# A change to a kernel

A Trainium2 kernel in Tile. Each change is traced through the code before it is run; then its result is given, and at the end why.

## The inputs

From the reference program:

~~~python
kernel_name = 'mk_macaron_d1_jaxref_r4_2dcbd9'
~~~

The reference program's inputs, by name, type and shape:

~~~text
L0_attn_x: float32 [8, 512, 512]
L0_attn_Wq: float32 [512, 1024]
L0_attn_Wk: float32 [512, 256]
L0_attn_Wv: float32 [512, 128]
L0_attn_Wo: float32 [512, 512]
L0_attn_lq1: float32 [16, 32]
L0_attn_lq2: float32 [16, 32]
L0_attn_lk1: float32 [16, 32]
L0_attn_lk2: float32 [16, 32]
L0_attn_rms_w: float32 [32]
L0_ffn_router_w: float32 [512, 16]
L0_ffn_router_b: float32 [16]
L0_ffn_expert_w: float32 [512, 512]
L0_ffn_expert_b: float32 [512]
~~~

## The kernel

This version passes the check below. Parts that the changes do not touch are left out, as marked.

~~~python
from contextlib import ExitStack
import concourse.bass as bass
import concourse.tile as tile
from concourse import mybir
from concourse._compat import with_exitstack
from concourse.masks import make_identity
F32 = mybir.dt.float32
I32 = mybir.dt.int32
AF = mybir.ActivationFunctionType
ALU = mybir.AluOpType
AX = mybir.AxisListType
PSUM = bass.MemoryType.PSUM
P = 128
B, S, E = 8, 512, 512
NT = B * S // P
TPB = S // P
EC = E // P
H, KVH, D = 16, 4, 32
R = H // KVH
NEXP = 16
TOPK = B * S // NEXP
LAM_INIT = 0.8 - 0.6 * 1.0
LN_EPS = 1e-5
RMS_EPS = 1e-8
BIG = 1e30
C_COSQ, C_SINQ, C_COSK, C_SINK = 0, S, 2 * S, 3 * S
C_SWAP = 4 * S
# ... lines 28 to 30 left out
C_ALL = C_SEG + B
@with_exitstack
def macaron_kernel(
    ctx: ExitStack,
    tc: tile.TileContext,
    x: bass.AP,
    wq: bass.AP,
    wk: bass.AP,
    wv: bass.AP,
    wo: bass.AP,
    lq1: bass.AP,
    lq2: bass.AP,
    lk1: bass.AP,
    lk2: bass.AP,
    rms_w: bass.AP,
    router_w: bass.AP,
    router_b: bass.AP,
    expert_w: bass.AP,
    expert_b: bass.AP,
    consts: bass.AP,
    out: bass.AP,
):
    nc = tc.nc
    xt = x.rearrange("b (i p) e -> b p i e", p=P)
    outt = out.rearrange("b (i p) e -> b p i e", p=P)
    keep = ctx.enter_context(tc.tile_pool(name="keep", bufs=1))
    x_sb = [keep.tile([P, TPB, E], F32, name=f"x{b}", tag=f"x{b}") for b in range(B)]
    for b in range(B):
        (nc.sync if b % 2 == 0 else nc.scalar).dma_start(x_sb[b], xt[b])
    rw_sb = keep.tile([P, EC, NEXP], F32, name="rw_sb")
    rb_sb = keep.tile([P, NEXP], F32, name="rb_sb")
    nc.gpsimd.dma_start(rw_sb, router_w.rearrange("(c p) n -> p c n", p=P))
    nc.gpsimd.dma_start(rb_sb, router_b.partition_broadcast(P))
    cst = keep.tile([P, C_BLK - C_COSK], F32, name="cst")
    nc.gpsimd.dma_start(cst, consts[:, C_COSK:C_BLK])
    cosk, sink = cst[:, :S], cst[:, S : 2 * S]
    swap = cst[:, C_SWAP - C_COSK : C_SWAP - C_COSK + P]
    ident = keep.tile([P, P], F32, name="ident")
    make_identity(nc, ident)
    mpos = keep.tile([P, S], F32, name="mpos")
    nc.gpsimd.memset(mpos, 0.0)
    nc.gpsimd.affine_select(
        out=mpos, in_=mpos, compare_op=ALU.is_ge, fill=BIG, base=S - P, pattern=[[-1, S]],
        channel_multiplier=1,
    )
    hsum = keep.tile([P, 4], F32, name="hsum")
    nc.gpsimd.memset(hsum, 1.0 / D)
    for base, mult in ((0, 1), (D - 1, -1)):
        nc.gpsimd.affine_select(
# ... lines 80 to 87 stand in the diff
    wk_sb = keep.tile([P, EC, 2 * KVH * D], F32, name="wk_sb")
    wv_sb = keep.tile([P, EC, KVH * D], F32, name="wv_sb")
    wo_sb = keep.tile([P, 2, 2, E], F32, name="wo_sb")
    nc.gpsimd.dma_start(wk_sb, wk.rearrange("(c p) n -> p c n", p=P))
    nc.gpsimd.dma_start(wv_sb, wv.rearrange("(c p) n -> p c n", p=P))
    nc.gpsimd.dma_start(wq_sb, wq.rearrange("(c p) n -> p c n", p=P))
    wo_v = wo.rearrange("(rh rl gp par d) n -> par rh d gp rl n", rh=2, rl=2, gp=2, par=2)
    for par in range(2):
        for rh in range(2):
            p0 = (2 * par + rh) * D
            for gp in range(2):
                nc.sync.dma_start(wo_sb[p0 : p0 + D, gp], wo_v[par, rh, :, gp])
    rms_sb = keep.tile([P, 1], F32, name="rms_sb")
    for g in range(KVH):
        nc.gpsimd.dma_start(rms_sb[g * D : (g + 1) * D, :], rms_w.rearrange("(d o) -> d o", o=1))
    neglam = keep.tile([P, H], F32, name="neglam")
    with tc.tile_pool(name="prep", bufs=1) as prep:
        sums = []
        for n, (a, c) in enumerate(((lq1, lk1), (lq2, lk2))):
            ta = prep.tile([P, H, D], F32, name=f"lqt{n}", tag=f"lqt{n}")
            tb = prep.tile([P, H, D], F32, name=f"lkt{n}", tag=f"lkt{n}")
            nc.gpsimd.dma_start(ta, a.partition_broadcast(P))
            nc.gpsimd.dma_start(tb, c.partition_broadcast(P))
            nc.vector.tensor_mul(ta, ta, tb)
            s = prep.tile([P, H], F32, name=f"lsum{n}", tag=f"lsum{n}")
            nc.vector.tensor_reduce(s, ta, AX.X, ALU.add)
            nc.scalar.activation(s, s, AF.Exp)
            sums.append(s)
        nc.vector.tensor_sub(neglam, sums[1], sums[0])
        nc.vector.tensor_scalar_add(neglam, neglam, -LAM_INIT)
        nc.vector.tensor_scalar(rms_sb, rms_sb, 1.0 - LAM_INIT, None, ALU.mult)
        wo_f = wo_sb.rearrange("p a b n -> p (a b n)")
        nc.vector.tensor_scalar(wo_f, wo_f, rms_sb, None, ALU.mult)
    def layernorm_stats(pool, b, tag):
        mv = pool.tile([P, TPB, 2], F32, name=f"mv_{tag}", tag="mv")
        for i in range(TPB):
            st = pool.tile([P, 6], F32, name=f"st_{tag}_{i}", tag="st")
            nc.vector.bn_stats(st, x_sb[b][:, i, :])
            nc.vector.bn_aggr(mv[:, i, :], st)
        rstd = pool.tile([P, TPB], F32, name=f"rstd_{tag}", tag="rstd")
        nc.scalar.activation(rstd, mv[:, :, 1], AF.Sqrt, bias=ln_eps)
        nc.vector.reciprocal(rstd, rstd)
        return mv, rstd
    def ffn(f: int, last: bool):
        with tc.tile_pool(name=f"ffn_y{f}", bufs=1) as yp, tc.tile_pool(
            name=f"ffn_w{f}", bufs=2
        ) as wp, tc.tile_pool(name=f"ffn_t{f}", bufs=2, space=PSUM) as pt, tc.tile_pool(
            name=f"ffn_p{f}", bufs=3, space=PSUM
        ) as py, tc.tile_pool(name=f"ffn_1{f}", bufs=1, space=PSUM) as p1:
            we_sb = yp.tile([P, EC, E], F32, name=f"we{f}", tag="we")
            eb_sb = yp.tile([P, E], F32, name=f"eb{f}", tag="eb")
# ... lines 139 to 143 left out
            seg = sel[:, C_SEG - C_BLK : C_SEG - C_BLK + B]
            y_sb = [yp.tile([P, TPB, E], F32, name=f"y{f}_{b}", tag=f"y{b}") for b in range(B)]
            lg = p1.tile([P, NT, NEXP], F32, name=f"lg{f}", tag="lg")
            for b in range(B):
                mv, rstd = layernorm_stats(wp, b, f"f{f}_{b}")
                for i in range(TPB):
                    n = b * TPB + i
                    xn = wp.tile([P, E], F32, name=f"xn{f}_{n}", tag="xn")
                    nc.vector.tensor_scalar(
                        xn, x_sb[b][:, i, :], mv[:, i, 0:1], rstd[:, i : i + 1],
                        ALU.subtract, ALU.mult,
                    )
                    tp = pt.tile([P, EC, P], F32, name=f"tp{f}_{n}", tag="tp")
                    for c in range(EC):
                        nc.tensor.transpose(tp[:, c, :], xn[:, c * P : (c + 1) * P], ident)
                    xnT = wp.tile([P, EC, P], F32, name=f"xnT{f}_{n}", tag="xnT")
                    nc.scalar.copy(xnT, tp)
                    yps = py.tile([P, E], F32, name=f"yps{f}_{n}", tag="yps")
                    for c in range(EC):
                        nc.tensor.matmul(
                            lg[:, n, :], xnT[:, c, :], rw_sb[:, c, :],
                            start=(c == 0), stop=(c == EC - 1),
                        )
                    for c in range(EC):
                        nc.tensor.matmul(
                            yps, xnT[:, c, :], we_sb[:, c, :],
                            start=(c == 0), stop=(c == EC - 1),
# ... lines 171 to 173 left out
            nc.vector.tensor_tensor(
                l_sb, lg, rb_sb.unsqueeze(1).to_broadcast([P, NT, NEXP]), ALU.add
# ... lines 176 to 181 left out
            nc.scalar.activation(l_sb, l_sb, AF.Exp)
            sm = yp.tile([P, NT], F32, name=f"sm{f}", tag="sm")
            nc.vector.tensor_reduce(sm, l_sb, AX.X, ALU.add)
            nc.vector.reciprocal(sm, sm)
            pr = yp.tile([P, TPB, B, NEXP], F32, name=f"pr{f}", tag="pr")
            nc.vector.tensor_tensor(
                pr.rearrange("p i b n -> p b i n"),
                l_sb.rearrange("p (b i) n -> p b i n", i=TPB),
                sm.rearrange("p (b i) -> p b i", i=TPB).unsqueeze(3).to_broadcast(
                    [P, B, TPB, NEXP]
                ),
                ALU.mult,
            )
            tp = pt.tile([P, TPB, P], F32, name=f"tps{f}", tag="tp")
            for i in range(TPB):
                nc.tensor.transpose(
                    tp[:, i, :], pr[:, i].rearrange("p b n -> p (b n)"), ident
                )
            st = yp.tile([P, S], F32, name=f"sT{f}", tag="sT")
            nc.vector.tensor_copy(st, tp.rearrange("p i t -> p (i t)"))
            thr = yp.tile([P, 1], I32, name=f"thr{f}", tag="thr")
            nc.vector.memset(thr, 0)
            gt = yp.tile([P, S], F32, name=f"gt{f}", tag="gt")
            for bit in range(29, -1, -1):
                cand = wp.tile([P, 1], I32, name=f"cand{f}_{bit}", tag="cand")
                nc.vector.tensor_scalar(cand, thr, 1 << bit, None, ALU.bitwise_or)
                cnt = wp.tile([P, 1], F32, name=f"cnt{f}_{bit}", tag="cnt")
                nc.vector.tensor_scalar(
                    gt, st, cand.bitcast(F32), None, ALU.is_ge, ALU.add, accum_out=cnt
                )
                tot = p1.tile([P, 1], F32, name=f"tot{f}_{bit}", tag="tot")
                nc.tensor.matmul(tot, blk, cnt, start=True, stop=True)
                ge = wp.tile([P, 1], I32, name=f"ge{f}_{bit}", tag="ge")
                nc.vector.tensor_scalar(ge, tot, TOPK - 0.5, None, ALU.is_ge)
                nc.vector.scalar_tensor_tensor(
                    thr, ge, bit, thr, ALU.logical_shift_left, ALU.bitwise_or
                )
            tf = thr.bitcast(F32)
            cg = yp.tile([P, 1], F32, name=f"cg{f}", tag="cg")
            ce = yp.tile([P, 1], F32, name=f"ce{f}", tag="ce")
            eq = yp.tile([P, S], F32, name=f"eq{f}", tag="eq")
            nc.vector.tensor_scalar(gt, st, tf, None, ALU.is_gt, ALU.add, accum_out=cg)
            nc.vector.tensor_scalar(eq, st, tf, None, ALU.is_equal, ALU.add, accum_out=ce)
            tot = p1.tile([P, 1], F32, name=f"tote{f}", tag="tot")
            nc.tensor.matmul(tot, blk, cg, start=True, stop=False)
            nc.tensor.matmul(tot, low, ce, start=False, stop=True)
            need = yp.tile([P, 1], F32, name=f"need{f}", tag="need")
            nc.vector.tensor_scalar(need, tot, -1.0, float(TOPK), ALU.mult, ALU.add)
            rank = yp.tile([P, S], F32, name=f"rank{f}", tag="rank")
            nc.vector.tensor_tensor_scan(rank, eq, eq, 0.0, ALU.add, ALU.max)
            nc.vector.scalar_tensor_tensor(eq, rank, need, eq, ALU.is_le, ALU.mult)
            nc.vector.tensor_add(gt, gt, eq)
            nc.vector.tensor_mul(gt, gt, st)
            cps = p1.tile([P, TPB, B], F32, name=f"cps{f}", tag="tot")
            for i in range(TPB):
                nc.tensor.matmul(
                    cps[:, i, :], gt[:, i * P : (i + 1) * P], seg, start=True, stop=True
                )
            wt = yp.tile([P, TPB, B], F32, name=f"wt{f}", tag="wt")
            nc.vector.tensor_scalar(wt, cps, 0.5, None, ALU.mult)
            for b in range(B):
                for i in range(TPB):
                    nc.vector.scalar_tensor_tensor(
                        x_sb[b][:, i, :], y_sb[b][:, i, :], wt[:, i, b : b + 1],
                        x_sb[b][:, i, :], ALU.mult, ALU.add,
                    )
                if last:
                    (nc.sync if b % 2 == 0 else nc.scalar).dma_start(outt[b], x_sb[b])
    def attention():
        with tc.tile_pool(name="at", bufs=2) as ap, tc.tile_pool(
            name="at_sc", bufs=1, space=PSUM
        ) as psc, tc.tile_pool(name="at_t", bufs=1, space=PSUM) as pt, tc.tile_pool(
            name="at_m", bufs=2, space=PSUM
        ) as pm, tc.manual_schedule():
# ... lines 256 to 410 stand in the diff
                u["sc"] = [
                    psc.tile([P, S], F32, name=f"sc{u['id']}_{j}", tag=f"sc{j}")
                    for j in range(4)
                ]
                for r in range(nr):
                    for j in range(4):
                        nc.tensor.matmul(
                            u["sc"][j][:, r * n : (r + 1) * n],
                            kq[1 + r0 + r][j * D : (j + 1) * D, i * P : (i + 1) * P],
                            kq[0][j * D : (j + 1) * D, :n], start=True, stop=True,
                        )
            def energies(u, js):
                n, nr = u["n"], u["nr"]
                if js[0] == 0:
                    u["e"] = ap.tile([P, 4, S], F32, name=f"e{u['id']}", tag="e")
                    u["nb"] = ap.tile([P, 4 * R], F32, name=f"nb{u['id']}", tag="nb")
                    u["z"] = ap.tile([P, 4 * R], F32, name=f"z{u['id']}", tag="z")
                for j in js:
                    for r in range(nr):
                        c = j * nr + r
                        nc.vector.tensor_tensor_reduce(
                            out=u["e"][:, j, r * n : (r + 1) * n],
                            in0=u["sc"][j][:, r * n : (r + 1) * n], in1=mpos[:, S - n :],
                            scale=1.0, scalar=3e38, op0=ALU.add, op1=ALU.min,
                            accum_out=u["nb"][:, c : c + 1],
                        )
            def exps(u):
                n, nr = u["n"], u["nr"]
                for j in range(4):
                    for r in range(nr):
                        c = j * nr + r
                        e = u["e"][:, j, r * n : (r + 1) * n]
                        nc.scalar.activation(
                            e, e, AF.Exp, bias=u["nb"][:, c : c + 1], scale=-1.0,
                            accum_out=u["z"][:, c : c + 1],
                        )
            def factors(u):
# ... lines 448 to 462 stand in the diff
                        c = j * nr + r
                        e = u["e"][:, j, r * n : (r + 1) * n]
                        nc.gpsimd.tensor_scalar(
                            e, e, u["rz"][:, c : c + 1], zl[:, par, r : r + 1], ALU.mult, ALU.mult
                        )
                    ed = u["e"][:, j, : nr * n].rearrange("p (r n) -> p r n", r=nr)[:, :, n - P :]
                    nc.gpsimd.affine_select(
                        out=ed, in_=ed, compare_op=ALU.is_ge, fill=-BIG, base=0,
                        pattern=[[0, nr], [-1, P]], channel_multiplier=1,
                    )
            def difference(u):
                n, nr = u["n"], u["nr"]
                u["t"] = ap.tile([P, 2, S], F32, name=f"t{u['id']}", tag="t")
                u["nm"] = ap.tile([P, 2, R], F32, name=f"nm{u['id']}", tag="nm")
                for par in range(2):
                    for r in range(nr):
                        s = slice(r * n, (r + 1) * n)
                        nc.vector.tensor_tensor_reduce(
                            out=u["t"][:, par, s], in0=u["e"][:, 2 * par, s],
                            in1=u["e"][:, 2 * par + 1, s],
                            scale=u["nrz"][:, par, r : r + 1], scalar=3e38,
                            op0=ALU.add, op1=ALU.min, accum_out=u["nm"][:, par, r : r + 1],
                        )
            def exps2(u):
                n, nr, gp, i = u["n"], u["nr"], u["gp"], u["i"]
                z2 = u["st"]["z2"]
                for par in range(2):
                    for r in range(nr):
                        rr = u["r0"] + r
                        col = i * H + (gp * 2 + rr % 2) * 4 + par * 2 + rr // 2
                        t = u["t"][:, par, r * n : (r + 1) * n]
                        nc.scalar.activation(
                            t, t, AF.Exp, bias=u["nm"][:, par, r : r + 1], scale=-1.0,
                            accum_out=z2[:, col : col + 1],
                        )
            def turn_pe(u):
                n, nr, i = u["n"], u["nr"], u["i"]
                if u["r0"] == 0:
                    u["grp"]["eT"] = ap.tile(
                        [P, 2, i + 1, R, P], F32, name=f"eT{u['id']}", tag=f"eT{i % 2}", bufs=1
                    )
                u["tp"] = [
                    pt.tile([P, S], F32, name=f"tp{u['id']}_{par}", tag=f"tp{par}")
                    for par in range(2)
                ]
                for par in range(2):
                    for c in range(i + 1):
                        for r in range(nr):
                            o = (c * nr + r) * P
                            nc.tensor.transpose(
                                u["tp"][par][:, o : o + P],
                                u["t"][:, par, r * n + c * P : r * n + (c + 1) * P], ident,
                            )
            def turn_copy(u, par):
                nr, r0, i = u["nr"], u["r0"], u["i"]
                o = u["grp"]["eT"][:, par, :, r0 : r0 + nr, :]
# ... lines 519 to 525 stand in the diff
            def values_pe(u):
                i, gp = u["i"], u["gp"]
                eT, v = u["grp"]["eT"], u["st"]["v"]
                av = misc(f"av{u['id']}")
                u["av"] = av
                for c in range(i + 1):
                    for par in range(2):
                        g = 2 * gp + par
                        for rh in range(2):
                            p0 = (2 * par + rh) * D
                            nc.tensor.matmul(
                                av[p0 : p0 + D, : 2 * P], v[:, c, g * D : (g + 1) * D],
                                eT[:, par, c, 2 * rh : 2 * rh + 2, :].rearrange(
                                    "p r t -> p (r t)"
                                ),
                                start=(c == 0), stop=(c == i), tile_position=(0, p0),
                            )
            def values_out(u):
                gp, i = u["gp"], u["i"]
                if gp == 0:
                    u["st"]["aT"][i] = ap.tile([P, 4, P], F32, name=f"aT{u['id']}",
                                               tag=f"aT{i}", bufs=1)
                nc.vector.tensor_copy(
# ... lines 549 to 570 stand in the diff
                        for r0 in range(0, R, nr):
# ... lines 572 to 706 stand in the diff
_OUT = ((B, S, E), "float32")
def _constants():
    import numpy as np
    c = np.zeros((P, C_ALL), np.float32)
    p = np.arange(P)
    theta = (1.0 / np.float32(10000.0) ** (np.arange(0, 2 * D, 2, dtype=np.float32) / np.float32(2 * D))).astype(np.float32)
    ang = np.arange(S, dtype=np.float32)[None, :] * theta[(p % (2 * D)) // 2][:, None]
    cos, sin = np.cos(ang), np.sin(ang)
    sin = np.where(p % 2 == 0, -1.0, 1.0)[:, None].astype(np.float32) * sin
    neg = np.float32(-1.0 / np.sqrt(D))
    c[:, C_COSQ : C_COSQ + S], c[:, C_SINQ : C_SINQ + S] = neg * cos, neg * sin
    c[:, C_COSK : C_COSK + S], c[:, C_SINK : C_SINK + S] = cos, sin
    c[p, C_SWAP + (p ^ 1)] = 1.0
    same = p[:, None] % NEXP == p[None, :] % NEXP
    c[:, C_BLK : C_BLK + P] = same
    c[:, C_LOW : C_LOW + P] = same & (p[:, None] // NEXP < p[None, :] // NEXP)
    c[p, C_SEG + p // NEXP] = 1.0
    return c
def kernel(**inputs):
    import numpy as np
    import concourse.bacc as bacc
    from concourse.bass_utils import run_bass_kernel_spmd
    a = {n: np.asarray(v) for n, v in inputs.items()}
    wq = a["L0_attn_Wq"].reshape(E, 2, 2, R, 2 * D).transpose(0, 1, 3, 2, 4).reshape(E, 2 * H * D)
    wo = a["L0_attn_Wo"].reshape(KVH, R, D, E).transpose(1, 0, 2, 3).reshape(E, E)
    arrays = {
        "x": a["L0_attn_x"],
        "wq": wq,
        "wk": a["L0_attn_Wk"],
        "wv": a["L0_attn_Wv"],
        "wo": wo,
        "lq1": a["L0_attn_lq1"],
        "lq2": a["L0_attn_lq2"],
        "lk1": a["L0_attn_lk1"],
        "lk2": a["L0_attn_lk2"],
        "rms_w": a["L0_attn_rms_w"],
        "router_w": a["L0_ffn_router_w"],
        "router_b": a["L0_ffn_router_b"],
        "expert_w": a["L0_ffn_expert_w"],
        "expert_b": a["L0_ffn_expert_b"],
        "consts": _constants(),
    }
    arrays = {f"in_{n}_dram": np.ascontiguousarray(v) for n, v in arrays.items()}
    nc = bacc.Bacc("TRN2", target_bir_lowering=False, num_devices=1)
    args = [
        nc.dram_tensor(n, v.shape, mybir.dt.from_np(v.dtype), kind="ExternalInput").ap()
        for n, v in arrays.items()
    ]
    args.append(
# ... lines 756 to 761 left out
~~~

## The check

Each version is built for the chip and then run in the instruction-level simulator with its race detector on. The run must end, and the outputs must be finite and agree with the reference within bounds. A version can fail by a data race, a semaphore race, a deadlock, NaN or inf, wrong values, a read of memory that it has not written, or a refusal by the build. The simulator fills memory that was never written with NaN and refuses most reads of bytes that still belong to an earlier tile. Tile gives a tile its slot at its first write; tiles of one tag take their slots in the order in which the code first writes them, while other ready work may be reordered; a deadlock over slots is found when the kernel is built.

## Change 1, to the kernel above

~~~diff
--- before.py
+++ after.py
@@ -80,8 +80,6 @@
             out=hsum, in_=hsum, compare_op=ALU.is_ge, fill=0.0, base=base,
             pattern=[[-D * mult, 4]], channel_multiplier=mult,
         )
-    mhalf = keep.tile([P, 2 * H], F32, name="mhalf")
-    nc.gpsimd.memset(mhalf, -0.5)
     ln_eps = keep.tile([P, 1], F32, name="ln_eps")
     nc.gpsimd.memset(ln_eps, LN_EPS)
     wq_sb = keep.tile([P, EC, 2 * H * D], F32, name="wq_sb")
@@ -256,155 +254,158 @@
             QSCALE = -1.0 / float(D) ** 0.5
             def misc(name):
                 return pm.tile([P, S], F32, name=name, tag="m")
-            def norm_chain(b, st):
-                st["mv"] = ap.tile([P, TPB, 2], F32, name=f"mv{b}", tag="mv")
+            def norm_steps(at, b, st):
+                mv = ap.tile([P, TPB, 2], F32, name=f"mv{b}", tag="mv")
                 rstd = ap.tile([P, TPB], F32, name=f"rstd{b}", tag="rstd")
                 nmr = ap.tile([P, TPB], F32, name=f"nmr{b}", tag="nmr")
-                st["hT"] = ap.tile([P, EC, S], F32, name=f"hT{b}", tag="hT", bufs=1)
-                mv = st["mv"]
+                hs, ps = {}, {}
                 def stats(i):
                     s6 = ap.tile([P, 6], F32, name=f"s6_{b}_{i}", tag="s6")
                     nc.vector.bn_stats(s6, x_sb[b][:, i, :])
                     nc.vector.bn_aggr(mv[:, i, :], s6)
                 def scale():
-                    nc.gpsimd.tensor_scalar(rstd, mv[:, :, 1], LN_EPS, None, ALU.add)
-                    nc.gpsimd.tensor_tensor(rstd, rstd, mhalf[:, :TPB], ALU.pow)
-                    nc.gpsimd.tensor_tensor(nmr, mv[:, :, 0], rstd, ALU.mult)
-                    nc.gpsimd.tensor_scalar(nmr, nmr, -1.0, None, ALU.mult)
-                hs = {}
+                    nc.scalar.activation(rstd, mv[:, :, 1], AF.Ln, bias=ln_eps)
+                    nc.scalar.activation(rstd, rstd, AF.Exp, scale=-0.5)
                 def apply(i):
-                    hs[i] = ap.tile([P, E], F32, name=f"h{b}_{i}", tag="h", bufs=1)
+                    if i == 0:
+                        nc.gpsimd.tensor_tensor(nmr, mv[:, :, 0], rstd, ALU.mult)
+                        nc.gpsimd.tensor_scalar(nmr, nmr, -1.0, None, ALU.mult)
+                    hs[i] = ap.tile([P, E], F32, name=f"h{b}_{i}", tag="sq")
                     nc.gpsimd.tensor_scalar(
                         hs[i], x_sb[b][:, i, :], rstd[:, i : i + 1], nmr[:, i : i + 1],
                         ALU.mult, ALU.add,
                     )
-                ps = {}
-                def turn_pe(i):
+                def turn(i):
                     ps[i] = misc(f"htp{b}_{i}")
                     for c in range(EC):
                         nc.tensor.transpose(
                             ps[i][:, c * P : (c + 1) * P], hs[i][:, c * P : (c + 1) * P], ident
                         )
-                def turn_act(i):
+                def put(i):
+                    if i == 0:
+                        st["hT"] = ap.tile([P, EC, S], F32, name=f"hT{b}", tag="hT", bufs=1)
                     nc.scalar.copy(
                         st["hT"][:, :, i * P : (i + 1) * P],
                         ps[i].rearrange("p (c t) -> p c t", c=EC),
                     )
                 for i in range(TPB):
-                    yield dict(DVE=lambda i=i: stats(i), cost=0.8)
-                yield dict(POOL=lambda: (scale(), apply(0)), cost=1.0)
-                for i in range(TPB):
-                    yield dict(
-                        PE=lambda i=i: turn_pe(i), ACT=lambda i=i: turn_act(i),
-                        POOL=(lambda i=i: apply(i + 1)) if i + 1 < TPB else None, cost=1.0,
-                    )
-            def value_chain(b, st):
-                v = ap.tile([P, TPB, KVH * D], F32, name=f"v{b}", tag="v")
-                st["v"] = v
-                ps = {}
+                    at(0 + i, "dve", lambda i=i: stats(i))
+                    at(6 + i, "pool", lambda i=i: apply(i))
+                    at(7 + i, "short", lambda i=i: turn(i))
+                    at(7 + i, "act mid", lambda i=i: put(i))
+                at(4, "act", scale)
+            def value_steps(at, o, b, st):
+                t = {}
                 def pe(h):
-                    ps[h] = misc(f"vps{b}_{h}")
-                    for ii in range(2):
-                        i = 2 * h + ii
+                    if h == 0:
+                        t["ps"] = misc(f"vps{b}")
+                    for i in (2 * h, 2 * h + 1):
                         for c in range(EC):
                             nc.tensor.matmul(
-                                ps[h][:, ii * P : (ii + 1) * P],
+                                t["ps"][:, i * P : (i + 1) * P],
                                 st["hT"][:, c, i * P : (i + 1) * P], wv_sb[:, c, :],
                                 start=(c == 0), stop=(c == EC - 1),
                             )
-                def act(h):
-                    nc.scalar.copy(
-                        v[:, 2 * h : 2 * h + 2, :].rearrange("p i d -> p (i d)"),
-                        ps[h][:, : 2 * P],
-                    )
-                for h in range(2):
-                    yield dict(PE=lambda h=h: pe(h), ACT=lambda h=h: act(h), cost=2.0)
-            def rope_chain(b, gp, n, st):
+                def act():
+                    st["v"] = ap.tile([P, TPB, KVH * D], F32, name=f"v{b}", tag="v")
+                    nc.scalar.copy(st["v"].rearrange("p i d -> p (i d)"), t["ps"])
+                at(o, "long 1", lambda: pe(0))
+                at(o, "long 2", lambda: pe(1))
+                at(o, "act", act)
+            def rope_steps(at, o, b, gp, n, st, early=False):
                 name = f"r{b}_{gp}_{n}"
                 c0 = gp * P if n == 0 else (gp * R + n - 1) * P
                 w = wk_sb if n == 0 else wq_sb
                 t = {}
-                def a_pe():
-                    t["ps"] = misc(f"{name}_ps")
-                    for c in range(EC):
+                def pe(h):
+                    if h == 0:
+                        t["ps"] = misc(f"{name}_ps")
+                    for c in (2 * h, 2 * h + 1):
                         nc.tensor.matmul(
                             t["ps"], w[:, c, c0 : c0 + P], st["hT"][:, c, :],
                             start=(c == 0), stop=(c == EC - 1),
                         )
-                def a_act():
+                def act():
                     t["raw"] = ap.tile([P, S], F32, name=f"{name}_raw", tag="raw")
                     nc.scalar.activation(
                         t["raw"], t["ps"], AF.Copy, scale=1.0 if n == 0 else QSCALE
                     )
-                def b_pe():
-                    t["sw"] = misc(f"{name}_sw")
-                    nc.tensor.matmul(t["sw"], swap, t["raw"], start=True, stop=True)
-                def b_pool():
-                    t["rc"] = ap.tile([P, S], F32, name=f"{name}_rc", tag="rc")
-                    nc.gpsimd.tensor_mul(t["rc"], t["raw"], cosk)
-                def b_dve():
-                    o = ap.tile([P, S], F32, name=name, tag=f"kq{n}")
-                    st["kq"][gp][n] = o
-                    nc.vector.tensor_mul(o, t["sw"], sink)
-                def c_dve():
-                    o = st["kq"][gp][n]
-                    nc.vector.tensor_add(o, o, t["rc"])
-                yield dict(PE=a_pe, ACT=a_act, cost=3.5)
-                yield dict(PE=b_pe, POOL=b_pool, DVE=b_dve, cost=1.2)
-                yield dict(DVE=c_dve, cost=0.6)
-            def finish_chain(b, i, st):
+                    t["sw"] = ap.tile([P, S], F32, name=f"{name}_sw", tag="sw")
+                    to = t["sw"].rearrange("(h two) t -> two h t", two=2)
+                    of = t["raw"].rearrange("(h two) t -> two h t", two=2)
+                    for two in range(2):
+                        nc.sync.dma_start(to[two], of[1 - two])
+                def pool():
+                    nc.gpsimd.tensor_mul(t["sw"], t["sw"], sink)
+                    nc.gpsimd.tensor_mul(t["raw"], t["raw"], cosk)
+                def dve():
+                    out = ap.tile([P, S], F32, name=name, tag=f"kq{n}")
+                    st["kq"][gp][n] = out
+                    nc.vector.tensor_add(out, t["raw"], t["sw"])
+                at(o, "long 1", lambda: pe(0))
+                at(o, "long 1" if early else "long 2", lambda: pe(1))
+                at(o, "act mid" if early else "act", act)
+                at(o if early else o + 1, "pool end" if early else "pool", pool)
+                at(o + 1 + (not early), "dve", dve)
+            def finish_steps(at, os, b, i, st):
                 name = f"f{b}_{i}"
                 t = {}
-                def a_pool():
-                    aT = st["aT"][i]
-                    t["sq"] = ap.tile([P, 4, P], F32, name=f"{name}_sq", tag="sq", bufs=1)
-                    nc.gpsimd.tensor_mul(t["sq"], aT, aT)
+                def square():
+                    t["sq"] = ap.tile([P, 4, P], F32, name=f"{name}_sq", tag="sq")
+                    nc.gpsimd.tensor_mul(t["sq"], st["aT"][i], st["aT"][i])
                     t["u"] = ap.tile([P, H], F32, name=f"{name}_u", tag="u")
                     z2 = st["z2"][:, i * H : (i + 1) * H]
                     nc.gpsimd.tensor_tensor(t["u"], z2, z2, ALU.mult)
-                def b_pe():
+                def sums():
                     t["ss"] = misc(f"{name}_ss")
                     for c in range(4):
                         nc.tensor.matmul(
                             t["ss"][:, c * 4 : (c + 1) * 4], t["sq"][:, c, :], hsum,
                             start=True, stop=True,
                         )
-                def b_dve():
+                def add_eps():
                     nc.vector.scalar_tensor_tensor(
                         t["u"], t["u"], RMS_EPS, t["ss"][:, :H], ALU.mult, ALU.add
                     )
-                def b_pool():
-                    nc.gpsimd.tensor_tensor(t["u"], t["u"], mhalf[:, :H], ALU.pow)
-                    t["ux"] = ap.tile([P, 4, P], F32, name=f"{name}_ux", tag="sq", bufs=1)
+                def root():
+                    nc.scalar.activation(t["u"], t["u"], AF.Ln)
+                    nc.scalar.activation(t["u"], t["u"], AF.Exp, scale=-0.5)
+                def spread():
+                    t["ux"] = ap.tile([P, 4, P], F32, name=f"{name}_ux", tag="sq")
                     nc.gpsimd.tensor_copy(
                         t["ux"].rearrange("p c (h d) -> p (c h) d", d=D),
                         t["u"].unsqueeze(2).to_broadcast([P, H, D]),
                     )
-                def c_pe():
+                def turn():
                     t["f"] = misc(f"{name}_f")
                     for c in range(4):
-                        nc.tensor.transpose(
-                            t["f"][:, c * P : (c + 1) * P],
-                            t["ux"][:, c, :], ident,
-                        )
-                def c_dve():
-                    t["an"] = ap.tile([P, 4, P], F32, name=f"{name}_an", tag="sq", bufs=1)
+                        nc.tensor.transpose(t["f"][:, c * P : (c + 1) * P], t["ux"][:, c, :], ident)
+                def norm():
+                    t["an"] = ap.tile([P, 4, P], F32, name=f"{name}_an", tag="sq")
                     nc.vector.tensor_tensor(
                         t["an"], st["aT"][i], t["f"].rearrange("p (c q) -> p c q", c=4), ALU.mult
                     )
-                def d_pe():
-                    t["o"] = misc(f"{name}_o")
-                    for c in range(4):
+                def pe(h):
+                    if h == 0:
+                        t["o"] = misc(f"{name}_o")
+                    for c in (2 * h, 2 * h + 1):
                         nc.tensor.matmul(
                             t["o"], t["an"][:, c, :], wo_sb[:, c // 2, c % 2, :],
                             start=(c == 0), stop=(c == 3),
                         )
-                def d_dve():
+                def residual():
                     nc.vector.tensor_add(x_sb[b][:, i, :], x_sb[b][:, i, :], t["o"])
-                yield dict(POOL=a_pool, cost=0.5)
-                yield dict(PE=b_pe, DVE=b_dve, POOL=b_pool, cost=1.0)
-                yield dict(PE=c_pe, DVE=c_dve, cost=1.0)
-                yield dict(PE=d_pe, DVE=d_dve, cost=3.5)
+                o0, o1, o2, o3, o4 = os
+                at(o0, "pool", square)
+                at(o1, "short", sums)
+                at(o1, "dve mid", add_eps)
+                at(o1, "act", root)
+                at(o2, "pool", spread)
+                at(o3, "short", turn)
+                at(o3, "dve mid", norm)
+                at(o4, "long 1", lambda: pe(0))
+                at(o4, "long 2", lambda: pe(1))
+                at(o4, "dve end", residual)
             def scores(u):
                 i, n, nr, r0 = u["i"], u["n"], u["nr"], u["r0"]
                 kq = u["st"]["kq"][u["gp"]]
@@ -448,15 +449,15 @@
                 nr = u["nr"]
                 u["rz"] = ap.tile([P, 4 * R], F32, name=f"rz{u['id']}", tag="rz")
                 nc.vector.reciprocal(u["rz"][:, : 4 * nr], u["z"][:, : 4 * nr])
-                u["nrz"] = ap.tile([P, 2, R], F32, name=f"nrz{u['id']}", tag="nrz")
-                rz0 = u["rz"][:, : 4 * nr].rearrange("p (q a r) -> p q a r", q=2, a=2)[:, :, 0, :]
-                nc.vector.tensor_scalar(u["nrz"][:, :, :nr], rz0, -1.0, None, ALU.mult)
             def weigh(u):
                 n, nr, r0, gp = u["n"], u["nr"], u["r0"], u["gp"]
                 zl = ap.tile([P, 2, R], F32, name=f"zl{u['id']}", tag="zl")
                 z0 = u["z"][:, : 4 * nr].rearrange("p (q a r) -> p q a r", q=2, a=2)[:, :, 0, :]
                 nl = neglam.rearrange("p (g q r) -> p g q r", g=2, q=2)[:, gp, :, r0 : r0 + nr]
                 nc.gpsimd.tensor_tensor(zl[:, :, :nr], z0, nl, ALU.mult)
+                u["nrz"] = ap.tile([P, 2, R], F32, name=f"nrz{u['id']}", tag="nrz")
+                rz0 = u["rz"][:, : 4 * nr].rearrange("p (q a r) -> p q a r", q=2, a=2)[:, :, 0, :]
+                nc.gpsimd.tensor_scalar(u["nrz"][:, :, :nr], rz0, -1.0, None, ALU.mult)
                 for par in range(2):
                     j = 2 * par + 1
                     for r in range(nr):
@@ -519,7 +520,7 @@
                 s = u["tp"][par][:, : (i + 1) * nr * P].rearrange(
                     "p (c r t) -> p c r t", c=i + 1, r=nr
                 )
-                if par == 0:
+                if par == 0 or i < 2:
                     nc.vector.tensor_copy(o, s)
                 else:
                     nc.scalar.copy(o, s)
@@ -549,22 +550,19 @@
                     u["st"]["aT"][i][:, 2 * gp : 2 * gp + 2, :].rearrange("p r t -> p (r t)"),
                     u["av"][:, : 2 * P],
                 )
-            def run(item, skip=()):
-                for eng in ("PE", "ACT", "DVE", "POOL"):
-                    if eng not in skip and item.get(eng):
-                        item[eng]()
-            def new_batch(b):
-                return dict(kq=[{}, {}])
-            sts = {0: new_batch(0)}
-            for ch in (norm_chain(0, sts[0]), value_chain(0, sts[0]),
-                       *(rope_chain(0, 0, n, sts[0]) for n in range(R + 1))):
-                for it in ch:
-                    run(it)
+            slots = {}
+            def placer(ph):
+                return lambda o, slot, fn: slots.setdefault((ph, o, slot), []).append(fn)
+            def fill(ph, o, slot):
+                for fn in slots.pop((ph, o, slot), ()):
+                    fn()
+            def new_batch():
+                return dict(kq=[{}, {}], aT={})
             blocks = []
-            phases = []
+            starts = []
             for b in range(B):
                 for gp in range(2):
-                    first = len(blocks)
+                    starts.append(len(blocks))
                     for i in range(TPB):
                         nr = (4, 2, 1, 1)[i]
                         grp = {}
@@ -572,135 +570,92 @@
                             blocks.append(dict(
                                 id=f"{b}_{gp}_{i}_{r0}", b=b, gp=gp, i=i, n=(i + 1) * P, nr=nr,
                                 r0=r0, grp=grp, last=(r0 + nr == R), phase=2 * b + gp,
-                                k=len(blocks),
                             ))
-                    phases.append((first, len(blocks)))
-            done = {}
-            def chains(ph):
+            K = len(blocks)
+            starts.append(K)
+            sts = {}
+            def plan(ph):
                 b, gp = divmod(ph, 2)
+                at = placer(ph)
                 if gp == 0:
-                    for n in range(R + 1):
-                        yield None, rope_chain(b, 1, n, sts[b])
-                        if b > 0 and n in (1, 3):
-                            yield (b - 1, 1, 2 + n // 2), finish_chain(b - 1, 2 + n // 2, sts[b - 1])
+                    if b < B:
+                        for n, o in enumerate((0, 0, 1, 2, 3)):
+                            rope_steps(at, o, b, 1, n, sts[b], early=(n == 0))
+                        if b + 1 < B:
+                            sts[b + 1] = new_batch()
+                            norm_steps(at, b + 1, sts[b + 1])
+                    if b > 0:
+                        finish_steps(at, (0, 1, 2, 4, 5), b - 1, 2, sts[b - 1])
+                        finish_steps(at, (2, 4, 5, 6, 7), b - 1, 3, sts[b - 1])
                 else:
                     if b + 1 < B:
-                        sts[b + 1] = new_batch(b + 1)
-                        yield None, norm_chain(b + 1, sts[b + 1])
-                    yield (b, 1, 0), finish_chain(b, 0, sts[b])
-                    if b + 1 < B:
-                        yield "wait", value_chain(b + 1, sts[b + 1])
-                        for n in range(R + 1):
-                            yield None, rope_chain(b + 1, 0, n, sts[b + 1])
-                            if n == 1:
-                                yield (b, 1, 1), finish_chain(b, 1, sts[b])
-                    else:
-                        yield (b, 1, 1), finish_chain(b, 1, sts[b])
-            class Side:
-                def __init__(self, ph):
-                    self.todo = [(need, list(ch)) for need, ch in chains(ph)]
-                    self.total = sum(it["cost"] for _, ch in self.todo for it in ch)
-                    self.spent = 0.0
-                    self.turn = 0
-                def next(self, not_from=None):
-                    ok, norms = [], False
-                    for need, ch in self.todo:
-                        if need == "wait" and ok:
-                            break
-                        if need is None or need == "wait" or need in done:
-                            if need in done:
-                                if norms:
-                                    continue
-                                norms = True
-                            ok.append(ch)
-                        if len(ok) == 2 or need == "wait":
-                            break
-                    if not ok:
-                        return None
-                    self.turn += 1
-                    ch = ok[self.turn % len(ok)]
-                    if ch is not_from:
-                        return None
-                    it = ch.pop(0)
-                    self.todo = [x for x in self.todo if x[1]]
-                    self.spent += it["cost"]
-                    return it, ch
-            def take(side, until, most=99):
-                items, ch = [], None
-                while side.todo and len(items) < most and side.spent < until * side.total - 1e-6:
-                    got = side.next(ch if most < 99 else None)
-                    if got is None:
-                        break
-                    it, ch = got
-                    items.append(it)
-                return items
-            K = len(blocks)
-            side = None
-            for k in range(K + 4):
+                        for n, o in enumerate((0, 0, 1, 2, 3)):
+                            rope_steps(at, o, b + 1, 0, n, sts[b + 1], early=(n == 0))
+                        value_steps(at, 4, b + 1, sts[b + 1])
+                    finish_steps(at, (3, 4, 5, 6, 7), b, 0, sts[b])
+                    finish_steps(at, (5, 6, 7, 8, 10), b, 1, sts[b])
+            sts[0] = new_batch()
+            order = ("pool", "short", "long 1", "long 2", "act mid", "dve", "dve mid", "act")
+            pre = placer(-1)
+            norm_steps(pre, 0, sts[0])
+            value_steps(pre, 11, 0, sts[0])
+            for n in range(R + 1):
+                rope_steps(pre, 12 + n, 0, 0, n, sts[0])
+            for o in range(20):
+                for slot in order:
+                    fill(-1, o, slot)
+            ph = -1
+            for k in range(K + 8):
                 u = blocks[k] if k < K else None
-                get = lambda d: blocks[k - d] if 0 <= k - d < K else None
-                u1, u2, u3 = get(1), get(2), get(3)
-                if u is not None and (k == 0 or blocks[k - 1]["phase"] != u["phase"]):
-                    if u["gp"] == 0:
-                        st = sts[u["b"]]
-                        st["aT"] = {}
-                        st["z2"] = ap.tile([P, TPB * H], F32, name=f"z2_{u['b']}", tag="z2")
-                    side = Side(u["phase"])
-                    lo, hi = phases[u["phase"]]
-                    tot = sum(blocks[m]["nr"] * blocks[m]["n"] + 400 * blocks[m]["nr"]
-                              for m in range(lo, hi - 1))
-                    acc = 0.0
+                u1, u2, u3 = (blocks[k - d] if 0 <= k - d < K else None for d in (1, 2, 3))
+                if k in starts:
+                    ph += 1
+                    lo = k
+                    plan(ph)
+                    if ph < 2 * B and ph % 2 == 0:
+                        sts[ph // 2]["z2"] = ap.tile([P, TPB * H], F32, name=f"z2_{ph // 2}",
+                                                     tag="z2")
+                o = k - lo
                 if u is not None:
                     u["st"] = sts[u["b"]]
                 if k == 0:
                     scores(u)
-                if u is not None:
-                    w = u["nr"] * u["n"] + 400 * u["nr"]
-                    half, full = (acc + w / 2) / tot, (acc + w) / tot
-                    acc += w
-                else:
-                    half = full = 2.0
                 if u3 is not None and u3["last"]:
                     values_pe(u3)
-                change = k + 1 < K and blocks[k + 1]["phase"] != u["phase"]
-                f1 = [] if change else take(side, half, 1 if u3 is not None and u3["last"] else 2)
-                for it in f1:
-                    if it.get("PE"):
-                        it["PE"]()
-                if u2 is not None:
-                    exps2(u2)
+                fill(ph, o, "short")
                 if u is not None:
-                    energies(u, (0, 1))
+                    energies(u, (0,))
                 if u1 is not None:
                     factors(u1)
                     weigh(u1)
+                fill(ph, o, "pool")
                 if u is not None:
-                    energies(u, (2, 3))
+                    energies(u, (1, 2, 3))
+                if u3 is not None and u3["last"]:
+                    values_out(u3)
+                fill(ph, o, "dve mid")
                 if u2 is not None:
                     turn_pe(u2)
+                fill(ph, o, "long 1")
                 if k + 1 < K:
                     blocks[k + 1]["st"] = sts[blocks[k + 1]["b"]]
-                    if change:
-                        for it in take(side, 2.0):
-                            run(it)
                     scores(blocks[k + 1])
                 if u is not None:
                     exps(u)
-                if u3 is not None and u3["last"]:
-                    values_out(u3)
-                    done[(u3["b"], u3["gp"], u3["i"])] = k
+                fill(ph, o, "act mid")
                 if u2 is not None:
                     turn_copy(u2, 0)
                     turn_copy(u2, 1)
-                for it in f1:
-                    run(it, skip=("PE",))
-                for it in take(side, full):
-                    run(it)
+                fill(ph, o, "dve")
                 if u1 is not None:
                     difference(u1)
-            for i in (2, 3):
-                for it in finish_chain(B - 1, i, sts[B - 1]):
-                    run(it)
+                fill(ph, o, "long 2")
+                if u1 is not None:
+                    exps2(u1)
+                fill(ph, o, "act")
+                fill(ph, o, "pool end")
+                fill(ph, o, "dve end")
+            assert not slots, list(slots)
     ffn(0, False)
     attention()
     ffn(1, True)
~~~

### Trace

1. Hunks, in order.
   - `mhalf` is dropped from `keep`.
   - The chains become placed steps. Norm uses Ln/Exp on ScalarE, and `h` moves from its own tag to `sq` (now 2 bufs). Value uses one full `m` bank.
   - Rope replaces the swap matmul with two SBUF-to-SBUF DMAs into a new tag `sw`; tag `rc` goes.
   - Finish uses Ln/Exp, and `sq` holds `sq`, `ux` and `an`.
   - `nrz` moves from VectorE to GpSimd.
   - `turn_copy` takes VectorE for `i < 2`.
   - The main loop gets named slots, `exps2` acts on u1 rather than u2, and `values_out` moves.

2. Space. Per partition `rc` gives back 2 x 2 KiB and `sw` takes 2 x 2 KiB. `h` gives back 2 KiB and the second `sq` buffer takes 2 KiB. `mhalf` gives back 128 B. There is no growth. PSUM stays at 4 (`sc`) + 2 (`tp`) + 2 (`m`) = 8 banks.

3. Are all slots consumed, given `assert not slots`? A phase has 1+2+4+4 = 11 blocks, so o runs 0 to 10. The largest placements are `put(3)` at 10 and `residual` at 10. Phase 16 starts at K and gets o = 0..7 from `range(K + 8)`; its last placement is 7. The prelude ends at 12+4+2 = 18, below 20, and `order` lists every slot name used there. The assertion holds.

4. Rope operands. After `act` writes `raw`, partitions of one parity go to the other through `to[two]` and `of[1 - two]`: 64 rows each, two rows apart in dim 0. Both halves of `sw` are written before `pool` multiplies it by `sink`. The result is raw*cos + swapped*sin, as before. `raw` and `sw` have 2 buffers: n=2 is written at o=1 "act", and n=0's last read is `dve` at o=1, filled earlier. n=3 at o=2 follows n=1's `dve` at o=2. No slot cycle appears.

5. Tag `sq`, even phase, in order of first writes: f2 `sq` o0, f2 `ux` o2, f3 `sq` o2 (f2 `sq` last read by `sums` o1), f2 `an` o4 (f2 `ux` turned in "short" o4), f3 `ux` o5 (f3 `sq` read o4), h0 o6 (f2 `an` read by o5 "long 2"), f3 `an` o6 (f3 `ux` turned o6 "short"), h1 o7 (h0 turned o7 "short"), h2 o8 (f3 `an` read at o7), h3 o9 (h1 turned o8 "short"). Odd phase: sq0 o3, ux0 o5, sq1 o5, an0 o6, ux1 o7, an1 o8; each predecessor is read out earlier. No deadlock here.

6. Tag `m`, two banks. At o=0 two rope sums are live. At even o=4 `f` and `ss` are live until "dve mid". At o=7 `htp` and `o` are live. At o=9 `av` and `htp` are live. Never three at once.
   `hT` (1 buffer) is rewritten at even o=7, after the last rope read at o=3. `eT0` for i=2 is first written at o=5, after `values_pe` of i=0 at o=3. Both close.

7. Ln/Exp: `rstd` is exp(-0.5 ln(var+eps)), with `ln_eps` written at the start. `root` does the same on `u`, a sum of squares plus `RMS_EPS`*z2². This equals the old power -0.5. `nrz` on GpSimd has SBUF operands only, and `weigh(u1)` precedes `difference(u1)`.

8. `exps2(u1)` follows `difference(u1)` in the same step, and `turn_pe(u2)` reads `t` one step later. For i=0 of phase 1 (k=11), `exps2` runs at k=12, so `z2` is ready by k=14.

9. Who writes `st["aT"][i]` before `square` reads it? `values_out` writes only `[:, 2 * gp : 2 * gp + 2, :]`, so both gp halves are needed. `finish_steps(at, (3, 4, 5, 6, 7), b, 0, sts[b])` places `square` by `at(o0, "pool", square)` at phase 1, o=3, "pool".
   Phase 1 starts at k=11, so o=3 is k=14 and u3 = blocks[11]: gp=1, i=0, nr=4, `last` true. In that step the loop calls `values_pe(u3)`, "short", `energies(u, (0,))`, `factors`/`weigh`, then `fill(ph, o, "pool")`, then `energies(u, (1, 2, 3))`, and only then `values_out(u3)`.
   `square` therefore comes before the write of columns 2:4.

10. Could another write cover that half? The gp=0 `values_out` of i=0 ran at k=3 and created `aT0_0..`, writing 0:2 only. No memset of `aT` is printed, and `square` multiplies the whole tile: `nc.gpsimd.tensor_mul(t["sq"], st["aT"][i], st["aT"][i])`. Dependencies follow code order, so the later copy becomes a write-after-read and cannot feed this read. Half of a tile that batch 0 is the first to use is read unwritten.

11. The other placements. i=1: last block o=2, `values_out` at o=5, `square` at o=5 "pool": the same order. i=3: last block o=10, `values_out` at o=2 of the next phase, `square` there at o=2 "pool": the same again. i=2: `values_out` at o=9, `square` at o=0 of the next phase, which is sound. The three bad placements repeat for every batch.

12. Weighing. The slot tags traced show no cycle, and the space is unchanged, so the build should finish. The fault in step 9 is certain on every schedule and is met at k=14, before any output of that batch. Its bytes have a slot but were never written by this tile, so the read itself should be refused; NaN in `u` would only follow from it. The forecast is a read of unwritten memory at the first `square`.

Verdict before the run: it reads memory that it has not written, or goes out of bounds (chance of passing: 4 in 100).

### Result

The version read memory that it had not written, or went out of bounds.

~~~text
RuntimeError: Attempt to read data for sbuf tensor aT0_0_0_0_1707 (id: 330) accessed memory that's potentially conflicting with
  - gt0_927 (line 202, id: 162)
~~~

## Trying a fix

Step 9 found this fault: the message's `aT0_0_0_0` is its tile, and `gt0` is a first `ffn` tile whose bytes remain in the unwritten half. The repair must put `square` behind `values_out`; the slot "dve mid" does so for step 11's placements too.

~~~diff
--- before.py
+++ after.py
@@ -397,5 +397,5 @@
                     nc.vector.tensor_add(x_sb[b][:, i, :], x_sb[b][:, i, :], t["o"])
                 o0, o1, o2, o3, o4 = os
-                at(o0, "pool", square)
+                at(o0, "dve mid", square)
                 at(o1, "short", sums)
                 at(o1, "dve mid", add_eps)
~~~

"dve mid" is filled directly after `values_out(u3)`, so both halves of `aT` exist at offsets 3, 5 and 2, and `sums` follows a step or more later. In tag `sq`, `spread` still precedes the next `square` at odd offset 5 and even offset 2, so the first-write order is unchanged. No tile is added and "dve mid" is filled in every step. What remains open is a value error from Ln/Exp flipping a selection in the second `ffn`, or a fault the first one hid. Chance of passing: 88 in 100.

The patched version passed the check.

The patched version passes, though it was not run on a chip. This is a cure: each `square` now follows the `values_out` that completes its tile, with i=2 ordered correctly before and after. Nothing of the change is given up. No other GpSimd call stands between the "pool" and "dve mid" slots, so that engine keeps its call order. The run does not test the hunks singly.

## Why change 1 failed

The rule comes from the check: most reads of bytes that still belong to an earlier tile are refused, the one in `square` among them, so every partial write of `aT` must precede a read of the whole.

In the kernel before the change, `need in done` held each `finish_chain` of a phase back until the loop had recorded its entry after `values_out`. The last batch's chains for i=2 and i=3 ran after the loop.

A chip would be harmed (not run): in program order the square takes stale columns, the previous batch's values in later batches, so the mean squares are wrong.

The trace in hindsight. The trace reached the cause; step 9 decided it, and step 10 excluded another writer. Recounted, 11 blocks per phase, k=14, and the three bad placements (i=0, 1, 3) hold.

Step 7 is false in "a sum of squares": `hsum` is filled with 1.0 / D, so `ss` is a mean of squares. Step 12 is false in "the space is unchanged": dropping `mhalf` takes off 128 B per partition, as step 2 counted.

The first result settles that the kernel built and that the read was refused before any NaN was reported. The patched version shows that the remaining placements satisfy the check.

To carry over. When work is moved from readiness tests such as `need in done` to fixed slots, find for each read that needs several partial writes the pass of the last write. The read must come in a later pass, or after that write in the code of the same pass.
